# A change to a kernel

A Trainium2 kernel in raw Bass. Each change is traced through the code before it is run; then its result is given, and at the end why.

## The inputs

The reference program's inputs, by name, type and shape:

~~~text
dense_ctx: float32 [2048, 16]
ids: int32 [2048, 40]
tbl_0: float32 [1250, 32]
tbl_1: float32 [1250, 32]
tbl_2: float32 [12500, 32]
tbl_3: float32 [12500, 32]
tbl_4: float32 [1000, 32]
tbl_5: float32 [1250, 32]
tbl_6: float32 [1000, 32]
tbl_7: float32 [125000, 32]
tbl_8: float32 [125000, 32]
tbl_9: float32 [1250, 32]
tbl_10: float32 [12500, 32]
tbl_11: float32 [1000, 32]
tbl_12: float32 [125000, 32]
tbl_13: float32 [1250, 32]
tbl_14: float32 [125000, 32]
tbl_15: float32 [12500, 32]
tbl_16: float32 [125000, 32]
tbl_17: float32 [1000, 32]
tbl_18: float32 [1250, 32]
tbl_19: float32 [12500, 32]
tbl_20: float32 [1000, 32]
tbl_21: float32 [1250, 32]
tbl_22: float32 [1250, 32]
tbl_23: float32 [1000, 32]
tbl_24: float32 [1250, 32]
tbl_25: float32 [1250, 32]
tbl_26: float32 [12500, 32]
tbl_27: float32 [1000, 32]
tbl_28: float32 [125000, 32]
tbl_29: float32 [12500, 32]
tbl_30: float32 [12500, 32]
tbl_31: float32 [1000, 32]
tbl_32: float32 [1250, 32]
tbl_33: float32 [1000, 32]
tbl_34: float32 [1250, 32]
tbl_35: float32 [1000, 32]
tbl_36: float32 [12500, 32]
tbl_37: float32 [1000, 32]
tbl_38: float32 [1250, 32]
tbl_39: float32 [12500, 32]
W_top1: float32 [796, 512]
b_top1: float32 [512]
W_top2: float32 [512, 256]
b_top2: float32 [256]
W_top3: float32 [256, 1]
L0_rec_W: float32 [780, 32, 32]
~~~

## The kernel

This version passes the check below. Parts that the changes do not touch are left out, as marked.

~~~python
from contextlib import ExitStack
import concourse.bass as bass
from concourse import mybir
F32 = mybir.dt.float32
BF16 = mybir.dt.bfloat16
FP16 = mybir.dt.float16
I32 = mybir.dt.int32
U32 = mybir.dt.uint32
ALU = mybir.AluOpType
ACT = mybir.ActivationFunctionType
P = 128
BATCH, FIELDS, E, DENSE = 2048, 40, 32, 16
H1, H2 = 512, 256
B = 512
GROUPS = BATCH // B
ROW_TILES = B // P
FPC = P // E
CHUNKS = FIELDS // FPC
TABLE_ROWS = [1250, 1250, 12500, 12500, 1000, 1250, 1000, 125000, 125000, 1250, 12500, 1000, 125000, 1250, 125000,
              12500, 125000, 1000, 1250, 12500, 1000, 1250, 1250, 1000, 1250, 1250, 12500, 1000, 125000, 12500,
              12500, 1000, 1250, 1000, 1250, 1000, 12500, 1000, 1250, 12500]
HOT = [3, 3, 3, 2]
HOT_CHUNKS = max(HOT)
HOT_IDS = [0, 1, 3]
BY_SIZE = sorted(range(FIELDS), key=lambda f: TABLE_ROWS[f])
ORDER = BY_SIZE[:2 * FPC] + BY_SIZE[3 * FPC:4 * FPC] + BY_SIZE[2 * FPC:3 * FPC] + BY_SIZE[4 * FPC:]
HOT_FIELDS = [f for k in range(HOT_CHUNKS) for f in ORDER[FPC * HOT_IDS[k]:FPC * HOT_IDS[k] + FPC]]
HOT_P = 125
SLICES = [TABLE_ROWS[f] // HOT_P for f in HOT_FIELDS]
assert all(TABLE_ROWS[f] % HOT_P == 0 and TABLE_ROWS[f] <= 2048 for f in HOT_FIELDS)
SLICE_KINDS = sorted(set(SLICES))
PARTS = 3
QUADS = [(c, c_i) for c in range(CHUNKS) for c_i in list(range(c)) + [c] * (c % 2)]
N_QUADS = len(QUADS)
ALL_QUADS = GROUPS * N_QUADS
FIRST_QUADS = [next(q for q in range(N_QUADS) if c in QUADS[q]) for c in range(CHUNKS)]
def is_diagonal(q):
    return QUADS[q][0] == QUADS[q][1]
def unit_of(q, r, s):
    if not is_diagonal(q):
        return r
    return {1: 0, 3: 2, 2: 1 if s < 2 else 3, 0: 3 if s < 2 else 1}[(r - s) % FPC]
def moving_chunk(q, unit):
    return QUADS[q][0] - (1 if is_diagonal(q) and unit < 2 else 0)
def partner_chunk(q, unit):
    return moving_chunk(q, unit) if is_diagonal(q) else QUADS[q][1]
Z_TILES = 7
FIRST_TILE = 3
DENSE_ROW = 16
def z_tile(q):
    return 0 if q < FIRST_TILE else 1 + (q - FIRST_TILE) // 8
TILE_STARTS = [next(q for q in range(N_QUADS) if z_tile(q) == t) for t in range(Z_TILES)]
TILE_ENDS = [max(q for q in range(N_QUADS) if z_tile(q) == t) for t in range(Z_TILES)]
def z_pos(q):
    return q - TILE_STARTS[z_tile(q)]
assert FPC * FIRST_TILE <= DENSE_ROW
SLOTS = 3
PROD_SLOTS = 3
GATHER_SLOTS = 5
E_SLOTS = 14
Z_SLOTS = 14
OH_SLOTS = 6
IDH_SLOTS = 2
N_M1, N_M2 = H1 // P, H2 // P
W_PIECES = [0, 2, 8, 18, 32, N_QUADS]
W_COLS = N_QUADS * P
TURN_LEAD = 2
HOT_LIST = [(g, k) for g in range(GROUPS) for k in range(HOT[g])]
GATHER_LIST = [(g, c) for g in range(GROUPS) for c in range(CHUNKS) if c not in HOT_IDS[:HOT[g]]]
GATHERED_FIELDS = [f for c in range(CHUNKS) if c not in HOT_IDS[:min(HOT)] for f in ORDER[FPC * c:FPC * c + FPC]]
IDS_ROWS = 8 * len(HOT_LIST)
IDS_COLS = FPC * B // 8
WARM_UP = [6, 12, 8]
FIRST_IDS = IDH_SLOTS * FPC
CHUNK_IDS = FPC * ROW_TILES
def hot_slices(c):
    return max(SLICES[FPC * c:FPC * c + FPC])
# ... lines 78 to 90 left out
HOT_STEPS = [("hot", h, kk) for h, (g, c) in enumerate(HOT_LIST) for kk in range(hot_slices(c))]
def slice_no(h, kk):
    return sum(hot_slices(c) for _, c in HOT_LIST[:h]) + kk
def builds(n):
    return sum(len(hot_runs(HOT_LIST[h][1], kk)) for _, h, kk in HOT_STEPS[:n])
def is_last(h, kk):
    return kk == hot_slices(HOT_LIST[h][1]) - 1
def slices_used(n):
    return sum(not is_last(h, kk) for _, h, kk in HOT_STEPS[:n])
def hot_chunk(g, c):
    h = HOT_LIST.index((g, c))
    return [step for step in HOT_STEPS if step[1] == h]
def turn(g, c):
    return [("turn", GATHER_LIST.index((g, c)))]
LAST = GROUPS - 1
EARLY_TILES = {0: [3, 4, 4, 4], LAST: [4, 5, 5, 6]}
def early_tiles(g, m):
    return EARLY_TILES[g][m] if g in EARLY_TILES else 0
def layer1_steps(g, m):
    return [("layer1", g, m, t) for t in range(early_tiles(g, m), Z_TILES)]
def early_steps(g, m):
    return [("early", g, m, t) for t in range(early_tiles(g, m))]
def layer2_steps(g, m):
    return [("layer2", g, m, k) for k in range(N_M1)]
def e_slot(g, c):
    return (g * CHUNKS + c) % E_SLOTS
def z_slot(g, t):
    return (g * Z_TILES + t) % Z_SLOTS
SIDE = [[] for _ in range(ALL_QUADS)]
BEFORE = []
def place(g, first, quads, steps):
    for n, step in enumerate(steps):
        SIDE[g * N_QUADS + first + n * quads // len(steps)].append(step)
    return first + quads
def place_pairs(g, first, pairs, steps):
    for n, step in enumerate(steps):
        SIDE[g * N_QUADS + 2 * (first + n * pairs // len(steps))].append(step)
for _c in range(2):
# ... lines 129 to 139 left out
place_pairs(0, 12, 2, early_steps(0, 0))
place_pairs(0, 14, 2, early_steps(0, 1))
place(0, 31, 1, turn(0, 8))
place_pairs(0, 16, 2, early_steps(0, 2))
place(0, 39, 1, turn(0, 9))
place_pairs(0, 21, 2, early_steps(0, 3))
place(1, 0, 1, turn(1, 2))
place_pairs(1, 1, 2, layer1_steps(0, 0))
place(1, 5, 1, turn(1, 4))
place_pairs(1, 3, 2, layer1_steps(0, 1))
place(1, 9, 1, turn(1, 5))
place_pairs(1, 5, 2, layer1_steps(0, 2))
place(1, 15, 1, turn(1, 6))
place_pairs(1, 8, 3, hot_chunk(2, 0))
place(1, 21, 1, turn(1, 7))
place_pairs(1, 11, 3, hot_chunk(2, 1))
place_pairs(1, 14, 1, layer1_steps(0, 3))
place(1, 29, 1, turn(1, 8))
place_pairs(1, 15, 2, layer2_steps(0, 0))
place_pairs(1, 17, 2, layer2_steps(0, 1))
place(1, 37, 1, turn(1, 9))
place(1, 38, 1, [("layer3", 0)])
place_pairs(1, 20, 5, hot_chunk(2, 2))
for _g in range(2, GROUPS):
    place(_g, 0, 1, turn(_g, 2))
    if HOT[_g] < 3:
        place(_g, 1, 1, turn(_g, 3))
    place_pairs(_g, 1, 2, layer1_steps(_g - 1, 0))
    place(_g, 5, 1, turn(_g, 4))
    place_pairs(_g, 3, 2, layer1_steps(_g - 1, 1))
    place(_g, 9, 1, turn(_g, 5))
    if _g < LAST:
        place_pairs(_g, 5, 3, hot_chunk(_g + 1, 0))
        place(_g, 15, 1, turn(_g, 6))
        place_pairs(_g, 8, 3, layer1_steps(_g - 1, 2))
        place(_g, 21, 1, turn(_g, 7))
        place_pairs(_g, 11, 3, hot_chunk(_g + 1, 1))
        place(_g, 27, 1, turn(_g, 8))
        if HOT[_g + 1] == 3:
            place_pairs(_g, 14, 3, layer1_steps(_g - 1, 3))
            place_pairs(_g, 17, 1, layer2_steps(_g - 1, 0))
            place(_g, 35, 1, turn(_g, 9))
            place_pairs(_g, 18, 1, layer2_steps(_g - 1, 1))
            place(_g, 37, 1, [("layer3", _g - 1)])
            place_pairs(_g, 19, 6, hot_chunk(_g + 1, 2))
        else:
            place_pairs(_g, 14, 4, layer1_steps(_g - 1, 3))
            place(_g, 35, 1, turn(_g, 9))
            place_pairs(_g, 18, 2, layer2_steps(_g - 1, 0))
            place_pairs(_g, 20, 2, layer2_steps(_g - 1, 1))
            place_pairs(_g, 22, 1, [("layer3", _g - 1)])
    else:
        place_pairs(_g, 5, 3, layer1_steps(_g - 1, 2))
        place(_g, 15, 1, turn(_g, 6))
        place_pairs(_g, 8, 3, layer1_steps(_g - 1, 3))
        place(_g, 21, 1, turn(_g, 7))
        place_pairs(_g, 11, 2, layer2_steps(_g - 1, 0))
        place_pairs(_g, 13, 2, layer2_steps(_g - 1, 1))
        place(_g, 29, 1, turn(_g, 8))
        place_pairs(_g, 15, 1, [("layer3", _g - 1)])
        for _m, (_first, _pairs) in enumerate([(16, 2), (18, 2), (20, 2), (22, 3)]):
            place_pairs(_g, _first, _pairs, early_steps(_g, _m))
        place(_g, 35, 1, turn(_g, 9))
def sums_first(n):
    return (n - 1) % N_QUADS in TILE_ENDS or all(step[0] == "turn" for step in SIDE[n])
def quad_of(step):
    return -1 if step in BEFORE else next(n for n in range(ALL_QUADS) if step in SIDE[n])
for _n, (_g, _c) in enumerate(GATHER_LIST):
    assert quad_of(("turn", _n)) < _g * N_QUADS + FIRST_QUADS[_c]
HOT_QUADS = [quad_of(step) for step in HOT_STEPS]
BUILD_QUADS = [0] * len(HOT_STEPS)
for _n in reversed(range(len(HOT_STEPS))):
    _ahead = HOT_QUADS[_n] - 2
    if _n + 1 < len(HOT_STEPS):
        _ahead = min(_ahead, BUILD_QUADS[_n + 1] - 1)
    BUILD_QUADS[_n] = max(_ahead, HOT_QUADS[_n - OH_SLOTS] if _n >= OH_SLOTS else -1, min(HOT_QUADS[_n], 0))
FIRST_EARLY = quad_of(("early", 0, 0, 0))
USES = []
for _step in BEFORE + [s for side in SIDE for s in side]:
    if _step[0] == "turn":
        USES.append(_step)
# ... lines 221 to 224 left out
    elif _step[0] == "layer1" and _step[3] == early_tiles(*_step[1:3]):
# ... lines 226 to 230 left out
USES += [("layer3", LAST)]
def use(*key):
    return USES.index(key)
def use_of(g, c):
    if c in HOT_IDS[:HOT[g]]:
        return use("hot", HOT_LIST.index((g, HOT_IDS.index(c))))
    return use("turn", GATHER_LIST.index((g, c)))
def dlrm_kernel(nc, tables, hot_tables, ids, ids_hot, ids_first, ids_half, dense_t, w_int, w1, b1, w2, b2, w3, out):
    with ExitStack() as ctx:
        def sb(name, shape, dt=F32):
            return ctx.enter_context(nc.sbuf_tensor(name, shape, dt))
        def psum(name, shape):
            return ctx.enter_context(nc.psum_tensor(name, shape, F32))
        def sem(name):
            return ctx.enter_context(nc.semaphore(name))
        w_sb = sb("w_sb", [P, W_COLS])
        e_t = sb("e_t", [P, E_SLOTS, B])
        prod = sb("prod", [P, PROD_SLOTS, FPC, B])
        z_t = sb("z_t", [P, Z_SLOTS, B])
        w1_sb = sb("w1_sb", [P, Z_TILES, H1])
        w2_sb = sb("w2_sb", [P, N_M1, H2])
        w3_sb = sb("w3_sb", [P, N_M2])
        b1_sb = sb("b1_sb", [P, N_M1])
        b2_sb = sb("b2_sb", [P, N_M2])
        h1_sb = sb("h1_sb", [P, N_M1, B])
# ... lines 256 to 272 left out
        shared_ps = psum("shared_ps", [P, B])
# ... lines 274 to 307 left out
        s_ones = sem("s_ones")
        s_w = [sem(f"s_w{i}") for i in range(len(W_PIECES) - 1)]
        s_mlp_w = sem("s_mlp_w")
        s_dense = sem("s_dense")
        s_rows = [sem(f"s_rows{i}") for i in range(GATHER_SLOTS)]
        s_filled = sem("s_filled")
        s_drained = sem("s_drained")
# ... lines 315 to 317 left out
        s_z_out = sem("s_z_out")
        s_mlp = sem("s_mlp")
        s_mlp_sum = sem("s_mlp_sum")
        s_first_relu = sem("s_first_relu")
        s_mlp_relu = sem("s_mlp_relu")
        s_out = sem("s_out")
        def half_banks(n, jj):
            return 2 * ((2 * n + jj // 2) % SLOTS) + jj % 2
# ... lines 326 to 333 left out
        def _(sp):
            def spread_ids(h):
                sp.wait_ge(s_hot, builds(slice_no(h - IDH_SLOTS + 1, 0)))
                sp.dma_start(idh[:, h % IDH_SLOTS, :, :].rearrange("p f b -> p (f b)"),
                             ids_half[h:h + 1, :].to_broadcast([P, FPC * B])).then_inc(s_idh[h % IDH_SLOTS], 16)
            def table(c):
                first, last = table_at(c, 0) * E, table_at(c + 1, 0) * E
                sp.dma_start(z_flat[:, stage_at + first:stage_at + last], hot_tables[:, first:last]).then_inc(
                    s_tab[c], 16)
            def second_half_of_first_table():
                cols = slice(table_at(0, FPC // 2) * E, table_at(1, 0) * E)
                sp.dma_start(z_flat[:, stage_at + cols.start:stage_at + cols.stop], hot_tables[:, cols]).then_inc(
                    s_tab[0], 16)
            def w_piece(i):
                cols = slice(W_PIECES[i] * P, W_PIECES[i + 1] * P)
                sp.dma_start(w_sb[:, cols], w_int[:, cols]).then_inc(s_w[i], 16)
            def dense(g):
                sp.wait_ge(s_z_out, g * Z_TILES + 1)
                sp.dma_start(z_t[DENSE_ROW:DENSE_ROW + DENSE, z_slot(g, 0), :],
                             dense_t[:, g * B:(g + 1) * B]).then_inc(s_dense, 16)
            def result(g):
                sp.wait_ge(s_drained, use("layer3", g) + 1)
                sp.dma_start(out[ROW_TILES * g:ROW_TILES * g + ROW_TILES, :], y_sb[0:P:E, :]).then_inc(s_out, 16)
            sp.dma_start(ids_sb[:, 0:CHUNK_IDS], ids[:, 0:CHUNK_IDS]).then_inc(s_ids, 16)
            second_half_of_first_table()
            sp.dma_start(ids_sb[:, CHUNK_IDS:], ids[:, CHUNK_IDS:]).then_inc(s_ids_rest, 16)
            table(1)
            sp.dma_start(ids_hot_sb[:], ids_hot).then_inc(s_hot_ids, 16)
            w_piece(0)
            for c in range(2, HOT_CHUNKS):
                table(c)
            w_piece(1)
            sp.wait_ge(s_half, 1)
            sp.dma_start(ids_half.rearrange("h (r c) -> (h r) c", r=8), ids_half_sb[:]).then_inc(s_scratch, 16)
            sp.wait_ge(s_scratch, 16)
            spread_ids(2)
            w_piece(2)
# ... lines 371 to 373 left out
                spread_ids(h)
            w_piece(4)
            sp.dma_start(w1_sb[:], w1).then_inc(s_mlp_w, 16)
            sp.dma_start(w2_sb[:], w2).then_inc(s_mlp_w, 16)
            sp.dma_start(w3_sb[:], w3).then_inc(s_mlp_w, 16)
            sp.dma_start(b1_sb[:], b1).then_inc(s_mlp_w, 16)
            sp.dma_start(b2_sb[:], b2).then_inc(s_mlp_w, 16)
            for g in range(GROUPS):
                dense(g)
                for h in range(IDH_SLOTS, len(HOT_LIST)):
                    if HOT_LIST[h - IDH_SLOTS][0] == g + 1:
                        spread_ids(h)
                if g >= 1:
                    result(g - 1)
            result(GROUPS - 1)
            sp.wait_ge(s_out, 16 * GROUPS)
        @block.gpsimd
        def _(pool):
            pool.memset(eye[:], 0.0).then_inc(s_blank, 1)
            pool.wait_ge(s_blank, 1)
            pool.affine_select(out=eye[:], in_=eye[:], compare_op=ALU.not_equal, fill=1.0, base=0,
                               pattern=[[-1, P]], channel_multiplier=1).then_inc(s_eye, 1)
            at = 0
            for slices in SLICE_KINDS:
                pool.iota(row_no_i[:, at:at + slices], pattern=[[1, slices]], base=0,
                          channel_multiplier=slices).then_inc(s_iota, 1)
                at += slices
            pool.wait_ge(s_ids, 16)
            for k, (g, c) in enumerate(GATHER_LIST):
                slot = k % GATHER_SLOTS
                if k == 1:
                    pool.wait_ge(s_ids_rest, 16)
                if k >= GATHER_SLOTS:
                    pool.wait_ge(s_filled, use("turn", k - GATHER_SLOTS) + 1)
                for f in range(FPC):
                    for t in range(ROW_TILES):
                        at = (k * FPC + f) * ROW_TILES + t
                        pool.indirect_dma_start(
                            out=rows[:, slot, t * FPC + f, :], out_offset=None, in_=tables[ORDER[FPC * c + f]],
                            in_offset=bass.IndirectOffsetOnAxis(ap=ids_sb[:, at:at + 1].bitcast(U32), axis=0),
                        ).then_inc(s_rows[slot], 16)
        @block.scalar
        def _(act):
            def side(step):
                if step[0] == "turn":
                    g, c = GATHER_LIST[step[1]]
                    act.wait_ge(s_filled, use(*step) + 1)
                    act.copy(e_t[:, e_slot(g, c), :], shared_ps[:]).then_inc(s_drained, 1)
                if step[0] == "hot" and is_last(step[1], step[2]):
                    g, k = HOT_LIST[step[1]]
                    act.wait_ge(s_filled, use(*step[:2]) + 1)
                    act.copy(e_t[:, e_slot(g, HOT_IDS[k]), :], shared_ps[:]).then_inc(s_drained, 1)
                if step[0] == "early" and step[1:3] != (LAST, 3) and step[3] == early_tiles(*step[1:3]) - 1:
                    act.wait_ge(s_filled, use(*step[:3]) + 1)
                    act.copy(h1_sb[:, step[2], :], shared_ps[:]).then_inc(s_drained, 1)
                if step[0] == "layer1" and step[3] == Z_TILES - 1:
                    _, g, m, _ = step
                    if early_tiles(g, m) > 0:
                        act.wait_ge(s_drained, use("layer1", g, m) + 1)
                        act.activation(h1_sb[:, m, :], h1_sb[:, m, :], ACT.Relu,
                                       bias=b1_sb[:, m:m + 1]).then_inc(s_first_relu, 1)
                    else:
                        act.wait_ge(s_filled, use("layer1", g, m) + 1)
                        act.activation(h1_sb[:, m, :], shared_ps[:], ACT.Relu,
                                       bias=b1_sb[:, m:m + 1]).then_inc(s_drained, 1)
                if step[0] == "layer2" and step[3] == N_M1 - 1:
                    _, g, m, _ = step
                    act.wait_ge(s_filled, use("layer2", g, m) + 1)
                    act.activation(h2_sb[:, m, :], shared_ps[:], ACT.Relu,
                                   bias=b2_sb[:, m:m + 1]).then_inc(s_drained, 1)
                if step[0] == "layer3":
                    g = step[1]
                    act.wait_ge(s_filled, use("layer3", g) + 1)
                    if g >= 1:
                        act.wait_ge(s_out, 16 * g)
                    act.copy(y_sb[:], shared_ps[:, 0:P]).then_inc(s_drained, 1)
            def first_parts(c):
                act.wait_ge(s_tab[c], 16 * (2 if c == 0 else 1))
                act.copy(parts(c, 0), upper_halves(stage_at, c)).then_inc(s_parts, 1)
                act.wait_ge(s_left, c + 1)
                act.copy(parts(c, 1), upper_halves(left_at, c)).then_inc(s_parts, 1)
            def z_out(n):
                g, q = divmod(n, N_QUADS)
                if q in TILE_ENDS:
                    act.wait_ge(s_added, n + 1)
                    act.copy(z_t[:, z_slot(g, TILE_ENDS.index(q)), :], z_ps[:]).then_inc(s_z_out, 1)
# ... lines 460 to 477 left out
                        first_parts(c)
            for n in range(0, ALL_QUADS, 2):
                if n == N_QUADS:
                    act.wait_ge(s_mlp_w, 5 * 16)
                if n >= 1 and sums_first(n):
                    z_out(n - 1)
                for step in SIDE[n]:
                    side(step)
                if n >= 1 and not sums_first(n):
                    z_out(n - 1)
                z_out(n)
                for step in SIDE[n + 1]:
                    side(step)
            z_out(ALL_QUADS - 1)
            for m in range(3):
                act.wait_ge(s_mlp_sum, m + 1)
                act.activation(h1_sb[:, m, :], h1_sb[:, m, :], ACT.Relu,
                               bias=b1_sb[:, m:m + 1]).then_inc(s_mlp_relu, 1)
            act.wait_ge(s_filled, use("early", LAST, 3) + 1)
            act.activation(h1_sb[:, 3, :], tail_layer1_ps(3), ACT.Relu, bias=b1_sb[:, 3:4]).then_inc(s_drained, 1)
            for m in range(N_M2):
                act.wait_ge(s_mlp, N_M1 - 1 + m + 1)
                act.activation(h2_sb[:, m, :], tail_layer2_ps(m), ACT.Relu,
                               bias=b2_sb[:, m:m + 1]).then_inc(s_mlp_relu, 1)
            act.wait_ge(s_filled, use("layer3", LAST) + 1)
            act.wait_ge(s_out, 16 * LAST)
            act.copy(y_sb[:], shared_ps[:, 0:P]).then_inc(s_drained, 1)
        @block.vector
        def _(dve):
# ... lines 507 to 517 left out
            def build(n):
                _, h, kk = HOT_STEPS[n]
                if kk == 0:
                    if h < IDH_SLOTS:
                        dve.wait_ge(s_first_idh, h + 1)
                    else:
                        dve.wait_ge(s_idh[h % IDH_SLOTS], 16 * (h // IDH_SLOTS))
                if n >= OH_SLOTS:
                    _, h_before, kk_before = HOT_STEPS[n - OH_SLOTS]
                    if is_last(h_before, kk_before):
                        dve.wait_ge(s_filled, use("hot", h_before) + 1)
                    else:
                        dve.wait_ge(s_hot_used, slices_used(n - OH_SLOTS + 1))
                for f, fields, slices in hot_runs(HOT_LIST[h][1], kk):
                    at = sum(k for k in SLICE_KINDS if k < slices) + kk
                    dve.tensor_scalar(onehot[:HOT_P, n % OH_SLOTS, f:f + fields, :],
                                      idh[:HOT_P, h % IDH_SLOTS, f:f + fields, :],
                                      row_no[:HOT_P, at:at + 1], None, ALU.is_equal).then_inc(s_hot, 1)
# ... lines 536 to 550 left out
            for n in range(ALL_QUADS):
                g, q = divmod(n, N_QUADS)
                for c in range(CHUNKS):
                    if FIRST_QUADS[c] == q:
                        dve.wait_ge(s_drained, use_of(g, c) + 1)
                dve.wait_ge(s_u, n + 1)
                if n >= PROD_SLOTS:
                    dve.wait_ge(s_added, n - PROD_SLOTS + 1)
                for half in range(2):
                    bank, slot = half_banks(n, 2 * half), e_slot(g, partner_chunk(q, 2 * half))
# ... lines 561 to 563 left out
                for h in range(len(HOT_STEPS)):
                    if BUILD_QUADS[h] == n:
                        build(h)
                for step in SIDE[n]:
                    if step[0] == "layer1" and step[3] == Z_TILES - 1 and early_tiles(*step[1:3]) > 0:
                        _, _, m, _ = step
                        dve.wait_ge(s_filled, use(*step[:3]) + 1)
                        dve.tensor_tensor(h1_sb[:, m, :], shared_ps[:], h1_sb[:, m, :], ALU.add).then_inc(s_drained, 1)
            for m in range(3):
                dve.wait_ge(s_mlp, m + 1)
                dve.wait_ge(s_drained, use("early", LAST, m) + 1)
                dve.tensor_tensor(h1_sb[:, m, :], tail_layer1_ps(m), h1_sb[:, m, :], ALU.add).then_inc(s_mlp_sum, 1)
        @block.tensor
        def _(pe):
# ... lines 578 to 583 left out
            for h in range(IDH_SLOTS):
                if h >= 1:
                    pe.wait_ge(s_first_idh, h)
                for f in range(FPC):
                    k = FPC * h + f
                    mm = pe.matmul(u_ps[:HOT_P, f, :], eye_half[:, k:k + 1].to_broadcast([FIRST_IDS, HOT_P]),
                                   first_ids_half, start=True, stop=True)
                mm.then_inc(s_first_spread, 1)
                for _ in range(WARM_UP[1 + h]):
                    pe.transpose(u_ps[:, 4, 0:P], eye[:], eye[:])
            pe.wait_ge(s_ones, FPC)
            def layer1(ps, g, m, t, start, stop):
                if t == 0:
                    pe.wait_ge(s_dense, 16 * (g + 1))
                pe.wait_ge(s_z_out, g * Z_TILES + t + 1)
                return pe.matmul(ps, w1_sb[:, t, m * P:(m + 1) * P], z_t[:, z_slot(g, t), :],
                                 start=start, stop=stop)
            def layer3(g):
                for k in range(N_M2):
                    for j in range(ROW_TILES):
                        mm = pe.matmul(shared_ps[E * j:E * j + 1, 0:P], w3_sb[:, k:k + 1],
                                       h2_sb[:, k, P * j:P * j + P], start=(k == 0), stop=(k == N_M2 - 1))
                mm.then_inc(s_filled, 1)
            def side(step):
                if step[0] == "hot":
                    _, h, kk = step
                    g, c = HOT_LIST[h]
                    n = slice_no(h, kk)
                    if kk == 0:
                        pe.wait_ge(s_drained, use("hot", h))
                        pe.wait_ge(s_parts, 2 * (c + 1))
                        pe.wait_ge(s_lo, c + 1)
                    pe.wait_ge(s_hot, builds(n + 1))
                    for part in range(PARTS):
                        for f in hot_fields(c, kk):
                            at = (table_at(c, f) + kk) * E
                            mm = pe.matmul(shared_ps[E * f:E * f + E, :], tab[:HOT_P, part, at:at + E],
                                           onehot[:HOT_P, n % OH_SLOTS, f, :], start=(kk == 0 and part == 0),
                                           stop=(kk == SLICES[FPC * c + f] - 1 and part == PARTS - 1))
                    mm.then_inc(s_filled if is_last(h, kk) else s_hot_used, 1)
                if step[0] == "turn":
                    _, k = step
                    slot = k % GATHER_SLOTS
                    pe.wait_ge(s_rows[slot], 16 * ROW_TILES * FPC * (k // GATHER_SLOTS + 1))
                    pe.wait_ge(s_drained, use("turn", k))
                    for t in range(ROW_TILES):
                        mm = pe.transpose(shared_ps[:, t * P:(t + 1) * P], whole_rows[:, slot, t, :], eye[:])
                    mm.then_inc(s_filled, 1)
                if step[0] == "layer1":
                    _, g, m, t = step
                    if t == early_tiles(g, m):
                        pe.wait_ge(s_drained, use("layer1", g, m))
                    mm = layer1(shared_ps[:], g, m, t, t == early_tiles(g, m), t == Z_TILES - 1)
                    if t == Z_TILES - 1:
                        mm.then_inc(s_filled, 1)
                if step[0] == "early":
                    _, g, m, t = step
                    if t == 0:
                        pe.wait_ge(s_drained, use("early", g, m))
                    last = (g, m) != (LAST, 3) and t == early_tiles(g, m) - 1
                    mm = layer1(shared_ps[:], g, m, t, t == 0, last)
                    if last:
                        mm.then_inc(s_filled, 1)
                if step[0] == "layer2":
                    _, g, m, k = step
                    if k == 0:
                        pe.wait_ge(s_drained, use("layer2", g, m))
                        if g == 0:
                            pe.wait_ge(s_first_relu, sum(t > 0 for t in EARLY_TILES[g]))
                    mm = pe.matmul(shared_ps[:], w2_sb[:, k, m * P:(m + 1) * P], h1_sb[:, k, :],
                                   start=(k == 0), stop=(k == N_M1 - 1))
                    if k == N_M1 - 1:
                        mm.then_inc(s_filled, 1)
                if step[0] == "layer3":
                    pe.wait_ge(s_drained, use("layer3", step[1]))
                    layer3(step[1])
            def multiply(n):
                g, q = divmod(n, N_QUADS)
                if n in W_PIECES[:-1]:
                    pe.wait_ge(s_w[W_PIECES.index(n)], 16)
                for c in range(CHUNKS):
                    if FIRST_QUADS[c] == q:
                        pe.wait_ge(s_drained, use_of(g, c) + 1)
                if n >= 1:
                    pe.wait_ge(s_prod, 2 * n - 1)
                if is_diagonal(q):
                    for r in range(FPC):
                        for s in range(FPC):
                            unit = unit_of(q, r, s)
                            mm = pe.matmul(u_ps[E * s:E * s + E, half_banks(n, unit), :],
                                           w_sb[E * r:E * r + E, q * P + E * s:q * P + E * s + E],
                                           e_t[E * r:E * r + E, e_slot(g, moving_chunk(q, unit)), :],
                                           start=True, stop=True)
                else:
                    for r in range(FPC):
                        mm = pe.matmul(u_ps[:, half_banks(n, r), :], w_sb[E * r:E * r + E, q * P:(q + 1) * P],
                                       e_t[E * r:E * r + E, e_slot(g, QUADS[q][0]), :], start=True, stop=True)
                mm.then_inc(s_u, 1)
            def add(n):
                g, q = divmod(n, N_QUADS)
                t = z_tile(q)
                pe.wait_ge(s_prod, 2 * n + 2)
                if q in TILE_STARTS and g * Z_TILES + t > 0:
                    pe.wait_ge(s_z_out, g * Z_TILES + t)
                pos = z_pos(q)
                for unit in range(FPC):
                    mm = pe.matmul(z_ps[E * unit:E * unit + E, :],
                                   ones[:, E - FPC - FPC * pos:2 * E - FPC - FPC * pos],
                                   prod[:, n % PROD_SLOTS, unit, :], start=(pos == 0), stop=(q in TILE_ENDS))
                mm.then_inc(s_added, 1)
            for step in BEFORE:
                side(step)
            for n in range(0, ALL_QUADS, 2):
                multiply(n)
                if n == FIRST_EARLY:
                    pe.wait_ge(s_mlp_w, 5 * 16)
                if n >= 1 and sums_first(n):
                    add(n - 1)
                for step in SIDE[n]:
# ... lines 703 to 707 left out
                for step in SIDE[n + 1]:
                    side(step)
            def tail_layer1(m, t):
                mm = layer1(tail_layer1_ps(m), LAST, m, t, m < 3 and t == EARLY_TILES[LAST][m], t == Z_TILES - 1)
                if t == Z_TILES - 1:
                    mm.then_inc(s_filled if m == 3 else s_mlp, 1)
            for m in range(2):
                for t in range(EARLY_TILES[LAST][m], Z_TILES - 1):
                    tail_layer1(m, t)
            add(ALL_QUADS - 1)
            for t in range(EARLY_TILES[LAST][2], Z_TILES - 1):
                tail_layer1(2, t)
            for m in range(N_M1):
                tail_layer1(m, Z_TILES - 1)
            for k in range(N_M1):
                if k == 3:
                    pe.wait_ge(s_drained, use("early", LAST, 3) + 1)
                else:
                    pe.wait_ge(s_mlp_relu, k + 1)
                for m in range(N_M2):
                    mm = pe.matmul(tail_layer2_ps(m), w2_sb[:, k, m * P:(m + 1) * P], h1_sb[:, k, :],
                                   start=(k == 0), stop=(k == N_M1 - 1))
                    if k == N_M1 - 1:
                        mm.then_inc(s_mlp, 1)
            pe.wait_ge(s_mlp_relu, N_M1 - 1 + N_M2)
            layer3(LAST)
def pair_index(i, j):
    return i * FIELDS - i * (i + 1) // 2 + j - i - 1
NO_PAIR = FIELDS * (FIELDS - 1) // 2
# ... lines 737 to 739 left out
def pair_of(q, r, s):
    j, i = fields_of(q, r, s)
    return pair_index(min(i, j), max(i, j)) if i != j else NO_PAIR
# ... lines 743 to 745 left out
def z_row_sources():
    none = NO_PAIR + DENSE
    source = [[none] * Z_TILES for _ in range(P)]
    for q in range(N_QUADS):
        for r in range(FPC):
            for s in range(FPC):
                k = pair_of(q, r, s)
                source[E * unit_of(q, r, s) + FPC * z_pos(q) + s][z_tile(q)] = k if k < NO_PAIR else none
    for d in range(DENSE):
        source[DENSE_ROW + d][0] = NO_PAIR + d
    return source
def kernel(**inputs):
    import numpy as np
    import concourse.bacc as bacc
    from concourse.bass_utils import run_bass_kernel_spmd
    x = {k: np.asarray(v) for k, v in inputs.items()}
    w = np.concatenate([x["L0_rec_W"], np.zeros((1, E, E), np.float32)])
    w = np.concatenate([w, w.swapaxes(1, 2)])
    which = np.array([[[pair_of(q, r, s) + (NO_PAIR + 1) * is_turned(q, r, s) for s in range(FPC)]
                       for q in range(N_QUADS)] for r in range(FPC)])
    w = w[which].transpose(0, 4, 1, 2, 3).reshape(P, W_COLS)
    w1 = np.concatenate([x["W_top1"], np.zeros((1, H1), np.float32)])[np.array(z_row_sources())]
    def fields(c):
        return ORDER[FPC * c:FPC * c + FPC]
    arrays = {
        "ids": np.stack([x["ids"][g * B:(g + 1) * B, fields(c)] for g, c in GATHER_LIST]).reshape(
            len(GATHER_LIST), ROW_TILES, P, FPC).transpose(2, 0, 3, 1).reshape(P, -1),
        "ids_hot": np.stack([x["ids"][g * B:(g + 1) * B, fields(HOT_IDS[k])].T for g, k in HOT_LIST]).reshape(
            IDS_ROWS, IDS_COLS),
        "hot_tables": np.pad(np.concatenate([x[f"tbl_{f}"].reshape(HOT_P, -1) for f in HOT_FIELDS], axis=1),
                             ((0, P - HOT_P), (0, 0))),
        "ids_first": x["ids"][:B, ORDER[:FIRST_IDS]].T,
        "dense_t": x["dense_ctx"].T,
        "w_int": w,
        "w1": w1,
        "b1": x["b_top1"].reshape(H1 // P, P).T,
        "w2": x["W_top2"].reshape(H1 // P, P, H2).transpose(1, 0, 2),
        "b2": x["b_top2"].reshape(H2 // P, P).T,
        "w3": x["W_top3"].reshape(H2 // P, P).T,
    }
    for f in GATHERED_FIELDS:
        arrays[f"tbl_{f}"] = x[f"tbl_{f}"]
    arrays = {k: np.ascontiguousarray(v) for k, v in arrays.items()}
    nc = bacc.Bacc("TRN2", target_bir_lowering=False, num_devices=1)
    ap = {k: nc.dram_tensor(k, a.shape, mybir.dt.from_np(a.dtype), kind="ExternalInput").ap()
          for k, a in arrays.items()}
    ids_half = nc.dram_tensor("ids_half", (len(HOT_LIST), FPC * B), FP16).ap()
    y = nc.dram_tensor("y", (GROUPS * ROW_TILES, P), F32, kind="ExternalOutput").ap()
    tables = {f: ap[f"tbl_{f}"] for f in GATHERED_FIELDS}
    dlrm_kernel(nc, tables, ap["hot_tables"], ap["ids"], ap["ids_hot"], ap["ids_first"], ids_half, ap["dense_t"], ap["w_int"],
                ap["w1"], ap["b1"], ap["w2"], ap["b2"], ap["w3"], y)
    r = run_bass_kernel_spmd(nc, [arrays], core_ids=[0])
    return r.results[0]["y"].reshape(BATCH, 1)
~~~

## The check

Each version is built for the chip and then run in the instruction-level simulator with its race detector on. The run must end, and the outputs must be finite and agree with the reference within bounds. A version can fail by a data race, a semaphore race, a deadlock, NaN or inf, wrong values, a read of memory that it has not written, or a refusal by the build. The simulator fills memory that was never written with NaN and refuses most reads of bytes that still belong to an earlier tile. The race detector takes semaphore waits and drains, with what follows from them, as order. Queue order serves between TensorE's matmuls and transposes, except in the row-tile case below; on another engine it does not order a compute instruction's write after an earlier compute instruction's read, whatever the distance. It also counts as data races, when nothing orders them, two engines on one PSUM bank and 32-partition quadrant, reads included; two matmuls from different row tiles of one tiling mode into one bank and quadrant; and two Pool instructions in which different Q7 cores both read or both write the same 16 partitions, the cores being counted from each operand's start partition. A wait on an engine's compute instruction covers its earlier compute instructions. Most reads of SBUF or PSUM bytes last written under another tensor's name are refused, padding included.

## Change 1, to the kernel above

~~~diff
--- before.py
+++ after.py
@@ -30,7 +30,13 @@
 assert all(TABLE_ROWS[f] % HOT_P == 0 and TABLE_ROWS[f] <= 2048 for f in HOT_FIELDS)
 SLICE_KINDS = sorted(set(SLICES))
 PARTS = 3
-QUADS = [(c, c_i) for c in range(CHUNKS) for c_i in list(range(c)) + [c] * (c % 2)]
+DIAGONAL_AT = {1: 1, 3: 1, 5: 3, 7: 3, 9: 9}
+QUADS = []
+for _c in range(CHUNKS):
+    _partners = list(range(_c))
+    if _c in DIAGONAL_AT:
+        _partners.insert(DIAGONAL_AT[_c], _c)
+    QUADS += [(_c, _c_i) for _c_i in _partners]
 N_QUADS = len(QUADS)
 ALL_QUADS = GROUPS * N_QUADS
 FIRST_QUADS = [next(q for q in range(N_QUADS) if c in QUADS[q]) for c in range(CHUNKS)]
@@ -45,20 +51,26 @@
 def partner_chunk(q, unit):
     return moving_chunk(q, unit) if is_diagonal(q) else QUADS[q][1]
 Z_TILES = 7
-FIRST_TILE = 3
-DENSE_ROW = 16
+TILE_QUADS = 8
 def z_tile(q):
-    return 0 if q < FIRST_TILE else 1 + (q - FIRST_TILE) // 8
+    return q // TILE_QUADS
 TILE_STARTS = [next(q for q in range(N_QUADS) if z_tile(q) == t) for t in range(Z_TILES)]
 TILE_ENDS = [max(q for q in range(N_QUADS) if z_tile(q) == t) for t in range(Z_TILES)]
 def z_pos(q):
     return q - TILE_STARTS[z_tile(q)]
-assert FPC * FIRST_TILE <= DENSE_ROW
+DENSE_RUNS = [(z_tile(q), E * unit_of(q, s, s) + FPC * z_pos(q) + s)
+              for q in range(TILE_STARTS[-1]) if is_diagonal(q) for s in range(0, FPC, 2)]
+DENSE_TILES = sorted({t for t, _ in DENSE_RUNS})
+assert 2 * len(DENSE_RUNS) == DENSE
+REST = E // FPC
+REST_TILE = Z_TILES - 1
+assert FPC * (N_QUADS - TILE_STARTS[REST_TILE]) == REST
 SLOTS = 3
 PROD_SLOTS = 3
 GATHER_SLOTS = 5
 E_SLOTS = 14
 Z_SLOTS = 14
+REST_SLOT, SPREAD_SLOT = 12, 13
 OH_SLOTS = 6
 IDH_SLOTS = 2
 N_M1, N_M2 = H1 // P, H2 // P
@@ -103,11 +115,19 @@
 def turn(g, c):
     return [("turn", GATHER_LIST.index((g, c)))]
 LAST = GROUPS - 1
-EARLY_TILES = {0: [3, 4, 4, 4], LAST: [4, 5, 5, 6]}
+EARLY_TILES = {0: [3, 3, 4, 5], LAST: [4, 4, 5, 5]}
 def early_tiles(g, m):
     return EARLY_TILES[g][m] if g in EARLY_TILES else 0
+RESTS = {}
+for _g in range(1, GROUPS):
+    for _m, _q in enumerate([q for q in range(N_QUADS) if is_diagonal(q)][1:4 if _g < LAST else 3]):
+        RESTS[_g * N_QUADS + _q] = (_g - 1, _m)
+def layer1_tiles(g, m):
+    return Z_TILES - ((g, m) in RESTS.values())
 def layer1_steps(g, m):
-    return [("layer1", g, m, t) for t in range(early_tiles(g, m), Z_TILES)]
+    return [("layer1", g, m, t) for t in range(early_tiles(g, m), layer1_tiles(g, m))]
+def rest_quad(g, m):
+    return next(n for n in RESTS if RESTS[n] == (g, m))
 def early_steps(g, m):
     return [("early", g, m, t) for t in range(early_tiles(g, m))]
 def layer2_steps(g, m):
@@ -115,7 +135,7 @@
 def e_slot(g, c):
     return (g * CHUNKS + c) % E_SLOTS
 def z_slot(g, t):
-    return (g * Z_TILES + t) % Z_SLOTS
+    return REST_SLOT if t == REST_TILE else (g * REST_TILE + t) % REST_SLOT
 SIDE = [[] for _ in range(ALL_QUADS)]
 BEFORE = []
 def place(g, first, quads, steps):
@@ -140,66 +160,59 @@
 place_pairs(0, 12, 2, early_steps(0, 0))
 place_pairs(0, 14, 2, early_steps(0, 1))
 place(0, 31, 1, turn(0, 8))
-place_pairs(0, 16, 2, early_steps(0, 2))
+place_pairs(0, 17, 2, early_steps(0, 2))
 place(0, 39, 1, turn(0, 9))
-place_pairs(0, 21, 2, early_steps(0, 3))
+place_pairs(0, 20, 3, early_steps(0, 3))
 place(1, 0, 1, turn(1, 2))
 place_pairs(1, 1, 2, layer1_steps(0, 0))
 place(1, 5, 1, turn(1, 4))
-place_pairs(1, 3, 2, layer1_steps(0, 1))
-place(1, 9, 1, turn(1, 5))
-place_pairs(1, 5, 2, layer1_steps(0, 2))
+place_pairs(1, 3, 3, hot_chunk(2, 0))
+place(1, 11, 1, turn(1, 5))
+place_pairs(1, 6, 2, layer1_steps(0, 1))
 place(1, 15, 1, turn(1, 6))
-place_pairs(1, 8, 3, hot_chunk(2, 0))
+place_pairs(1, 8, 3, hot_chunk(2, 1))
 place(1, 21, 1, turn(1, 7))
-place_pairs(1, 11, 3, hot_chunk(2, 1))
-place_pairs(1, 14, 1, layer1_steps(0, 3))
+place_pairs(1, 12, 1, layer1_steps(0, 2))
 place(1, 29, 1, turn(1, 8))
-place_pairs(1, 15, 2, layer2_steps(0, 0))
-place_pairs(1, 17, 2, layer2_steps(0, 1))
-place(1, 37, 1, turn(1, 9))
-place(1, 38, 1, [("layer3", 0)])
+place_pairs(1, 15, 1, layer1_steps(0, 3))
+place_pairs(1, 16, 2, layer2_steps(0, 0))
+place_pairs(1, 18, 2, layer2_steps(0, 1))
+place(1, 38, 1, turn(1, 9))
+place(1, 39, 1, [("layer3", 0)])
 place_pairs(1, 20, 5, hot_chunk(2, 2))
-for _g in range(2, GROUPS):
-    place(_g, 0, 1, turn(_g, 2))
-    if HOT[_g] < 3:
-        place(_g, 1, 1, turn(_g, 3))
-    place_pairs(_g, 1, 2, layer1_steps(_g - 1, 0))
-    place(_g, 5, 1, turn(_g, 4))
-    place_pairs(_g, 3, 2, layer1_steps(_g - 1, 1))
-    place(_g, 9, 1, turn(_g, 5))
-    if _g < LAST:
-        place_pairs(_g, 5, 3, hot_chunk(_g + 1, 0))
-        place(_g, 15, 1, turn(_g, 6))
-        place_pairs(_g, 8, 3, layer1_steps(_g - 1, 2))
-        place(_g, 21, 1, turn(_g, 7))
-        place_pairs(_g, 11, 3, hot_chunk(_g + 1, 1))
-        place(_g, 27, 1, turn(_g, 8))
-        if HOT[_g + 1] == 3:
-            place_pairs(_g, 14, 3, layer1_steps(_g - 1, 3))
-            place_pairs(_g, 17, 1, layer2_steps(_g - 1, 0))
-            place(_g, 35, 1, turn(_g, 9))
-            place_pairs(_g, 18, 1, layer2_steps(_g - 1, 1))
-            place(_g, 37, 1, [("layer3", _g - 1)])
-            place_pairs(_g, 19, 6, hot_chunk(_g + 1, 2))
-        else:
-            place_pairs(_g, 14, 4, layer1_steps(_g - 1, 3))
-            place(_g, 35, 1, turn(_g, 9))
-            place_pairs(_g, 18, 2, layer2_steps(_g - 1, 0))
-            place_pairs(_g, 20, 2, layer2_steps(_g - 1, 1))
-            place_pairs(_g, 22, 1, [("layer3", _g - 1)])
-    else:
-        place_pairs(_g, 5, 3, layer1_steps(_g - 1, 2))
-        place(_g, 15, 1, turn(_g, 6))
-        place_pairs(_g, 8, 3, layer1_steps(_g - 1, 3))
-        place(_g, 21, 1, turn(_g, 7))
-        place_pairs(_g, 11, 2, layer2_steps(_g - 1, 0))
-        place_pairs(_g, 13, 2, layer2_steps(_g - 1, 1))
-        place(_g, 29, 1, turn(_g, 8))
-        place_pairs(_g, 15, 1, [("layer3", _g - 1)])
-        for _m, (_first, _pairs) in enumerate([(16, 2), (18, 2), (20, 2), (22, 3)]):
-            place_pairs(_g, _first, _pairs, early_steps(_g, _m))
-        place(_g, 35, 1, turn(_g, 9))
+place(2, 0, 1, turn(2, 2))
+place_pairs(2, 1, 2, layer1_steps(1, 0))
+place(2, 5, 1, turn(2, 4))
+place_pairs(2, 3, 2, hot_chunk(3, 0))
+place(2, 9, 1, turn(2, 5))
+place_pairs(2, 5, 3, layer1_steps(1, 1))
+place(2, 15, 1, turn(2, 6))
+place_pairs(2, 8, 3, hot_chunk(3, 1))
+place(2, 21, 1, turn(2, 7))
+place_pairs(2, 11, 3, layer1_steps(1, 2))
+place(2, 29, 1, turn(2, 8))
+place_pairs(2, 15, 4, layer1_steps(1, 3))
+place(2, 37, 1, turn(2, 9))
+place_pairs(2, 19, 2, layer2_steps(1, 0))
+place_pairs(2, 21, 2, layer2_steps(1, 1))
+place_pairs(2, 23, 1, [("layer3", 1)])
+place(3, 0, 1, turn(3, 2))
+place(3, 1, 1, turn(3, 3))
+place_pairs(3, 1, 2, layer1_steps(2, 0))
+place(3, 5, 1, turn(3, 4))
+place_pairs(3, 3, 2, layer1_steps(2, 2))
+place(3, 9, 1, turn(3, 5))
+place_pairs(3, 5, 3, layer1_steps(2, 1))
+place(3, 15, 1, turn(3, 6))
+place_pairs(3, 8, 3, layer1_steps(2, 3))
+place(3, 21, 1, turn(3, 7))
+place_pairs(3, 11, 2, layer2_steps(2, 0))
+place_pairs(3, 13, 2, layer2_steps(2, 1))
+place(3, 29, 1, turn(3, 8))
+place_pairs(3, 15, 1, [("layer3", 2)])
+for _m, (_first, _pairs) in enumerate([(16, 2), (18, 2), (20, 2), (22, 3)]):
+    place_pairs(3, _first, _pairs, early_steps(3, _m))
+place(3, 35, 1, turn(3, 9))
 def sums_first(n):
     return (n - 1) % N_QUADS in TILE_ENDS or all(step[0] == "turn" for step in SIDE[n])
 def quad_of(step):
@@ -214,6 +227,8 @@
         _ahead = min(_ahead, BUILD_QUADS[_n + 1] - 1)
     BUILD_QUADS[_n] = max(_ahead, HOT_QUADS[_n - OH_SLOTS] if _n >= OH_SLOTS else -1, min(HOT_QUADS[_n], 0))
 FIRST_EARLY = quad_of(("early", 0, 0, 0))
+for _n, (_g, _m) in RESTS.items():
+    assert all(quad_of(step) < _n for step in layer1_steps(_g, _m))
 USES = []
 for _step in BEFORE + [s for side in SIDE for s in side]:
     if _step[0] == "turn":
@@ -235,7 +250,8 @@
     if c in HOT_IDS[:HOT[g]]:
         return use("hot", HOT_LIST.index((g, HOT_IDS.index(c))))
     return use("turn", GATHER_LIST.index((g, c)))
-def dlrm_kernel(nc, tables, hot_tables, ids, ids_hot, ids_first, ids_half, dense_t, w_int, w1, b1, w2, b2, w3, out):
+def dlrm_kernel(nc, tables, hot_tables, ids, ids_hot, ids_first, ids_half, dense_t, w_int, w1, w1_rest, b1, w2, b2,
+                w3, out):
     with ExitStack() as ctx:
         def sb(name, shape, dt=F32):
             return ctx.enter_context(nc.sbuf_tensor(name, shape, dt))
@@ -248,6 +264,7 @@
         prod = sb("prod", [P, PROD_SLOTS, FPC, B])
         z_t = sb("z_t", [P, Z_SLOTS, B])
         w1_sb = sb("w1_sb", [P, Z_TILES, H1])
+        w1_rest_sb = sb("w1_rest_sb", [P, N_M1 * E])
         w2_sb = sb("w2_sb", [P, N_M1, H2])
         w3_sb = sb("w3_sb", [P, N_M2])
         b1_sb = sb("b1_sb", [P, N_M1])
@@ -308,7 +325,8 @@
         s_ones = sem("s_ones")
         s_w = [sem(f"s_w{i}") for i in range(len(W_PIECES) - 1)]
         s_mlp_w = sem("s_mlp_w")
-        s_dense = sem("s_dense")
+        s_dense = {t: sem(f"s_dense{t}") for t in DENSE_TILES}
+        s_rest = sem("s_rest")
         s_rows = [sem(f"s_rows{i}") for i in range(GATHER_SLOTS)]
         s_filled = sem("s_filled")
         s_drained = sem("s_drained")
@@ -347,10 +365,20 @@
             def w_piece(i):
                 cols = slice(W_PIECES[i] * P, W_PIECES[i + 1] * P)
                 sp.dma_start(w_sb[:, cols], w_int[:, cols]).then_inc(s_w[i], 16)
-            def dense(g):
-                sp.wait_ge(s_z_out, g * Z_TILES + 1)
-                sp.dma_start(z_t[DENSE_ROW:DENSE_ROW + DENSE, z_slot(g, 0), :],
-                             dense_t[:, g * B:(g + 1) * B]).then_inc(s_dense, 16)
+            def dense(g, t):
+                sp.wait_ge(s_z_out, g * Z_TILES + t + 1)
+                for i, (tile, row) in enumerate(DENSE_RUNS):
+                    if tile == t:
+                        sp.dma_start(z_t[row:row + 2, z_slot(g, t), :],
+                                     dense_t[2 * i:2 * i + 2, g * B:(g + 1) * B]).then_inc(s_dense[t], 16)
+            def spread_rest(g):
+                sp.wait_ge(s_z_out, (g + 1) * Z_TILES)
+                if g >= 1:
+                    sp.wait_ge(s_filled, max(use("layer1", g - 1, m) for n, (_, m) in RESTS.items() if n // N_QUADS == g) + 1)
+                for r in range(FPC):
+                    for u in range(FPC):
+                        sp.dma_start(z_t[E * r + REST * u:E * r + REST * u + REST, SPREAD_SLOT, :],
+                                     z_t[E * u:E * u + REST, REST_SLOT, :]).then_inc(s_rest, 16)
             def result(g):
                 sp.wait_ge(s_drained, use("layer3", g) + 1)
                 sp.dma_start(out[ROW_TILES * g:ROW_TILES * g + ROW_TILES, :], y_sb[0:P:E, :]).then_inc(s_out, 16)
@@ -374,17 +402,24 @@
                 spread_ids(h)
             w_piece(4)
             sp.dma_start(w1_sb[:], w1).then_inc(s_mlp_w, 16)
+            sp.dma_start(w1_rest_sb[:], w1_rest).then_inc(s_mlp_w, 16)
             sp.dma_start(w2_sb[:], w2).then_inc(s_mlp_w, 16)
             sp.dma_start(w3_sb[:], w3).then_inc(s_mlp_w, 16)
             sp.dma_start(b1_sb[:], b1).then_inc(s_mlp_w, 16)
             sp.dma_start(b2_sb[:], b2).then_inc(s_mlp_w, 16)
             for g in range(GROUPS):
-                dense(g)
-                for h in range(IDH_SLOTS, len(HOT_LIST)):
-                    if HOT_LIST[h - IDH_SLOTS][0] == g + 1:
-                        spread_ids(h)
+                dense(g, DENSE_TILES[0])
+                spreads = [h for h in range(IDH_SLOTS, len(HOT_LIST)) if HOT_LIST[h - IDH_SLOTS][0] == g + 1]
+                for h in spreads[:2]:
+                    spread_ids(h)
+                for t in DENSE_TILES[1:]:
+                    dense(g, t)
+                for h in spreads[2:]:
+                    spread_ids(h)
                 if g >= 1:
                     result(g - 1)
+                if g < LAST:
+                    spread_rest(g)
             result(GROUPS - 1)
             sp.wait_ge(s_out, 16 * GROUPS)
         @block.gpsimd
@@ -426,7 +461,7 @@
                 if step[0] == "early" and step[1:3] != (LAST, 3) and step[3] == early_tiles(*step[1:3]) - 1:
                     act.wait_ge(s_filled, use(*step[:3]) + 1)
                     act.copy(h1_sb[:, step[2], :], shared_ps[:]).then_inc(s_drained, 1)
-                if step[0] == "layer1" and step[3] == Z_TILES - 1:
+                if step[0] == "layer1" and step[3] == layer1_tiles(*step[1:3]) - 1:
                     _, g, m, _ = step
                     if early_tiles(g, m) > 0:
                         act.wait_ge(s_drained, use("layer1", g, m) + 1)
@@ -478,7 +513,7 @@
                         first_parts(c)
             for n in range(0, ALL_QUADS, 2):
                 if n == N_QUADS:
-                    act.wait_ge(s_mlp_w, 5 * 16)
+                    act.wait_ge(s_mlp_w, 6 * 16)
                 if n >= 1 and sums_first(n):
                     z_out(n - 1)
                 for step in SIDE[n]:
@@ -565,7 +600,7 @@
                     if BUILD_QUADS[h] == n:
                         build(h)
                 for step in SIDE[n]:
-                    if step[0] == "layer1" and step[3] == Z_TILES - 1 and early_tiles(*step[1:3]) > 0:
+                    if step[0] == "layer1" and step[3] == layer1_tiles(*step[1:3]) - 1 and early_tiles(*step[1:3]) > 0:
                         _, _, m, _ = step
                         dve.wait_ge(s_filled, use(*step[:3]) + 1)
                         dve.tensor_tensor(h1_sb[:, m, :], shared_ps[:], h1_sb[:, m, :], ALU.add).then_inc(s_drained, 1)
@@ -593,8 +628,8 @@
                     pe.transpose(u_ps[:, 4, 0:P], eye[:], eye[:])
             pe.wait_ge(s_ones, FPC)
             def layer1(ps, g, m, t, start, stop):
-                if t == 0:
-                    pe.wait_ge(s_dense, 16 * (g + 1))
+                if t in DENSE_TILES:
+                    pe.wait_ge(s_dense[t], 16 * sum(tile == t for tile, _ in DENSE_RUNS) * (g + 1))
                 pe.wait_ge(s_z_out, g * Z_TILES + t + 1)
                 return pe.matmul(ps, w1_sb[:, t, m * P:(m + 1) * P], z_t[:, z_slot(g, t), :],
                                  start=start, stop=stop)
@@ -666,9 +701,18 @@
                         pe.wait_ge(s_drained, use_of(g, c) + 1)
                 if n >= 1:
                     pe.wait_ge(s_prod, 2 * n - 1)
+                if n in RESTS:
+                    pe.wait_ge(s_rest, 16 * FPC * FPC * (RESTS[n][0] + 1))
+                    for r in range(FPC):
+                        m = RESTS[n][1]
+                        mm = pe.matmul(shared_ps[E * r:E * r + E, :], w1_rest_sb[E * r:E * r + E, E * m:E * m + E],
+                                       z_t[E * r:E * r + E, SPREAD_SLOT, :], start=False, stop=True)
+                    mm.then_inc(s_filled, 1)
                 if is_diagonal(q):
                     for r in range(FPC):
                         for s in range(FPC):
+                            if n in RESTS and r == s:
+                                continue
                             unit = unit_of(q, r, s)
                             mm = pe.matmul(u_ps[E * s:E * s + E, half_banks(n, unit), :],
                                            w_sb[E * r:E * r + E, q * P + E * s:q * P + E * s + E],
@@ -696,7 +740,7 @@
             for n in range(0, ALL_QUADS, 2):
                 multiply(n)
                 if n == FIRST_EARLY:
-                    pe.wait_ge(s_mlp_w, 5 * 16)
+                    pe.wait_ge(s_mlp_w, 6 * 16)
                 if n >= 1 and sums_first(n):
                     add(n - 1)
                 for step in SIDE[n]:
@@ -751,8 +795,10 @@
             for s in range(FPC):
                 k = pair_of(q, r, s)
                 source[E * unit_of(q, r, s) + FPC * z_pos(q) + s][z_tile(q)] = k if k < NO_PAIR else none
-    for d in range(DENSE):
-        source[DENSE_ROW + d][0] = NO_PAIR + d
+    for i, (t, row) in enumerate(DENSE_RUNS):
+        for d in range(2):
+            assert source[row + d][t] == none
+            source[row + d][t] = NO_PAIR + 2 * i + d
     return source
 def kernel(**inputs):
     import numpy as np
@@ -765,6 +811,7 @@
                        for q in range(N_QUADS)] for r in range(FPC)])
     w = w[which].transpose(0, 4, 1, 2, 3).reshape(P, W_COLS)
     w1 = np.concatenate([x["W_top1"], np.zeros((1, H1), np.float32)])[np.array(z_row_sources())]
+    w1_rest = w1[:, REST_TILE, :].reshape(FPC, E, H1)[:, :REST].reshape(E, N_M1, FPC, E).transpose(2, 0, 1, 3).reshape(P, -1)
     def fields(c):
         return ORDER[FPC * c:FPC * c + FPC]
     arrays = {
@@ -778,6 +825,7 @@
         "dense_t": x["dense_ctx"].T,
         "w_int": w,
         "w1": w1,
+        "w1_rest": w1_rest,
         "b1": x["b_top1"].reshape(H1 // P, P).T,
         "w2": x["W_top2"].reshape(H1 // P, P, H2).transpose(1, 0, 2),
         "b2": x["b_top2"].reshape(H2 // P, P).T,
@@ -793,6 +841,6 @@
     y = nc.dram_tensor("y", (GROUPS * ROW_TILES, P), F32, kind="ExternalOutput").ap()
     tables = {f: ap[f"tbl_{f}"] for f in GATHERED_FIELDS}
     dlrm_kernel(nc, tables, ap["hot_tables"], ap["ids"], ap["ids_hot"], ap["ids_first"], ids_half, ap["dense_t"], ap["w_int"],
-                ap["w1"], ap["b1"], ap["w2"], ap["b2"], ap["w3"], y)
+                ap["w1"], ap["w1_rest"], ap["b1"], ap["w2"], ap["b2"], ap["w3"], y)
     r = run_bass_kernel_spmd(nc, [arrays], core_ids=[0])
     return r.results[0]["y"].reshape(BATCH, 1)
~~~

### Trace

1. Hunks in order.
- `QUADS` moves the diagonals through `DIAGONAL_AT`.
- z tiles become eight quads each. Dense rows go to `DENSE_RUNS`, and `REST`, `REST_TILE`, `REST_SLOT` and `SPREAD_SLOT` appear.
- `EARLY_TILES` changes. `RESTS`, `layer1_tiles` and `rest_quad` are new, and `layer1_steps` is shortened.
- `z_slot` becomes twelve rotating slots plus slot 12 for tile 6.
- The `place` schedule of `SIDE` is rewritten for groups 0 to 3, with an assert on `RESTS`.
- `w1_rest_sb`, the `s_dense` dictionary and `s_rest` are added.
- SP: `dense(g, t)`, `spread_rest`, one more `s_mlp_w` load (6 * 16), and a reordered group loop.
- ACT and DVE: the last layer1 step is tested with `layer1_tiles(...) - 1`.
- PE: the `s_dense[t]` waits, the rest matmuls into `shared_ps` inside `multiply`, and the skipped r == s units.
- Host: dense sources and `w1_rest`.

2. Quad numbers. Chunks 1 to 9 start at 0, 2, 4, 8, 12, 18, 24, 32, 40. Diagonals fall at 1, 4+1=5, 12+3=15, 24+3=27, 40+9=49. `N_QUADS` stays 50. `TILE_ENDS` is 7, 15, 23, 31, 39, 47, 49. Tile 6 holds quads 48 and 49, so 4*2 = 8 = `REST`, and that assert holds.

3. Dense rows. For s=0 `unit_of(q,s,s)` is 3, for s=2 it is 1. Quad 1 gives rows 100 and 38, quad 5 gives 116 and 54 (tile 0). Quad 15 gives 124 and 62 (tile 1), quad 27 gives 108 and 46 (tile 3). That is 8 runs of 2 rows = 16. Each pair is a same-field row, so `assert source[row + d][t] == none` holds. `s_dense[0]` counts 64 per group, the others 32, matching `sum(tile == t ...)`.

4. Do the skipped r == s units leave NaN? Quads 55, 65 and so on leave stale `u_ps` values of earlier quads in those quadrants. They are finite, and the z rows they yield are overwritten by the dense DMAs after `s_z_out`. No NaN arises here.

5. Rest matmul legality. `shared_ps[E*r:E*r+E]` takes row tile r into quadrant r, so no two row tiles meet in one quadrant. Operands start at 32r in both SBUF tensors. `start=False` accumulates onto the bits set by the layer1 group's `start=True`; the Trainium skill's PSUM page states that a matmul without `first_mm` adds where the bit is set. `w1_rest_sb` is covered by the wait for all six `s_mlp_w` loads.

6. Does another step write `shared_ps` between a layer1 group and its rest? `RESTS` is {55:(0,0), 65:(0,1), 77:(0,2), 105:(1,0), 115:(1,1), 127:(1,2), 155:(2,0), 165:(2,1)}. In group 1, layer1(0,0) sits at n=52, 52, 54 with turn(1,4) in `SIDE[55]`; layer1(0,1) at 62, 62, 64; layer1(0,2), by `place_pairs(1, 12, 1, ...)`, has both steps at 50+24=74. `SIDE[75]` to `SIDE[77]` are empty, and turn(1,8) is at 79. The pair loop's middle lines are left out, but `SIDE[n+1]` comes last. Nothing intervenes.

7. Slots. Group 0 uses 0 to 5 and group 1 uses 6 to 11; group 2 reuses 0 to 5 from its quad 7 on, after the group 0 reads. `SPREAD_SLOT` is rewritten only after `s_filled` of the previous rests. Slot 12 is rewritten at n=99, after PE has waited `s_rest` at 55, which reaches ACT through `s_added`. These are ordered.

8. Who waits for a rest, and what does the rest need? For group 0 early tiles exist, so DVE runs, inside `for step in SIDE[n]`, `dve.wait_ge(s_filled, use(*step[:3]) + 1)` when `step[3] == layer1_tiles(*step[1:3]) - 1`, i.e. t = 5. The increment now comes only from `mm.then_inc(s_filled, 1)` in `multiply(rest quad)`.
- m=0: DVE waits at n=54 after products of 54. PE issues multiply(55), which needs `s_prod >= 2*55-1 = 109`; DVE has reached 110. It passes.
- m=1: DVE waits at n=64; multiply(65) needs 129, available 130. It passes.
- m=2: DVE waits at n=74, but the rest is in multiply(77). DVE's `s_prod` stands at 2*75 = 150.

9. Follow m=2. PE passes multiply(75) (needs 149) and add(74) (needs 150). At n=76, multiply(76) runs `pe.wait_ge(s_prod, 2 * n - 1)`, which is 151. That is the first half of quad 75's product. DVE handles quad 75 only after leaving `SIDE[74]`, and there it waits for `s_filled` of use("layer1", 0, 2). PE posts that in multiply(77), behind multiply(76). The half-product lines are left out, but two increments per quad follow from the printed waits 2n-1 and 2n+2, and they lie in the loop before `SIDE[n]`.

10. Can anything else supply that `s_filled` count? Steps after n=74 on PE all queue behind the same point; layer1 t=5 itself adds nothing, since the increment in `side` needs `t == Z_TILES - 1`. ACT is also stuck at `SIDE[74]` on `s_drained`, which DVE would raise. `rest_quad` is defined but no printed line calls it, so the DVE add is not moved to 77. The cycle PE, DVE, PE is closed on every schedule. The assert `quad_of(step) < _n` (74 < 77) does not exclude it.

11. Groups 1 and 2 have no DVE add. ACT waits at 104, 114, 126 for rests at 105, 115, 127, each in the same pair, and at 154 and 164 likewise. Those would not close a cycle.

12. The tail. `EARLY_TILES[LAST][3]` is now 5, so early steps cover tiles 0 to 4 for m=3. The printed tail gives m=3 only `tail_layer1(m, Z_TILES - 1)`, tile 6. Tile 5 (quads 40 to 47) is never added for m=3 in the last group, so values there would be wrong. It is met only after n=199.

13. Weighing. The wait of step 9 is met in group 1 at n=74 to 76, certain on every schedule; the missing tile of step 12 lies far behind it. No race was found before that point. The forecast is a deadlock: PE waiting for `s_prod >= 151`, DVE for `s_filled` of layer1(0,2).

Verdict before the run: it deadlocks (chance of passing: 2 in 100).

### Result

The version deadlocked.

~~~text
DeadlockException: Deadlock detected!
simulate(): machine quiescent with 50 timeline(s) still parked — deadlock:
  core 0 I-1037: parked on SemWait { wait: SyncWait { sync_type: semaphore, id: 141, ant_name: Some("s_filled"), wait_mode: sem_ge_imm, wait_value: Some(28), wait_reg: None }, receive_overhead_ns: 8 }
  core 0 I-125: parked on SemWait { wait: SyncWait { sync_type: semaphore, id: 146, ant_name: Some("s_z_out"), wait_mode: sem_ge_imm, wait_value: Some(11), wait_reg: None }, receive_overhead_ns: 0 }
  core 0 I-1721: parked on SemWait { wait: SyncWait { sync_type: semaphore, id: 142, ant_name: Some("s_drained"), wait_mode: sem_ge_imm, wait_value: Some(27), wait_reg: None }, receive_overhead_ns: 8 }
[cut]
~~~

## Trying a fix

Steps 8 to 10 found it. In the cut message, `s_drained` >= 27 is likely ACT's wait in `SIDE[74]`, 28 likely Pool's on turn(1,8), 11 likely SP's `dense(1, 3)`. DVE's add belongs at quad 77. Step 12's missing tile 5 joins the tail.

~~~diff
--- before.py
+++ after.py
@@ -600,8 +600,10 @@
                     if BUILD_QUADS[h] == n:
                         build(h)
-                for step in SIDE[n]:
-                    if step[0] == "layer1" and step[3] == layer1_tiles(*step[1:3]) - 1 and early_tiles(*step[1:3]) > 0:
-                        _, _, m, _ = step
-                        dve.wait_ge(s_filled, use(*step[:3]) + 1)
+                sums = [step[1:3] for step in SIDE[n] if step[0] == "layer1" and step[3] == Z_TILES - 1]
+                if n in RESTS:
+                    sums.append(RESTS[n])
+                for sum_g, m in sums:
+                    if early_tiles(sum_g, m) > 0:
+                        dve.wait_ge(s_filled, use("layer1", sum_g, m) + 1)
                         dve.tensor_tensor(h1_sb[:, m, :], shared_ps[:], h1_sb[:, m, :], ALU.add).then_inc(s_drained, 1)
             for m in range(3):
@@ -760,6 +762,7 @@
                     tail_layer1(m, t)
             add(ALL_QUADS - 1)
-            for t in range(EARLY_TILES[LAST][2], Z_TILES - 1):
-                tail_layer1(2, t)
+            for m in range(2, N_M1):
+                for t in range(EARLY_TILES[LAST][m], Z_TILES - 1):
+                    tail_layer1(m, t)
             for m in range(N_M1):
                 tail_layer1(m, Z_TILES - 1)
~~~

At quads 55, 65 and 77 DVE now adds after that quad's products, so `multiply(77)` gets its 153 and posts the rest. ACT's wait in `SIDE[74]` spans no tile end before 81, so it closes no new cycle. The tail adds tile 5 for m=3 into the open group, likely `shared_ps`. The remaining risk is what the deadlock hid: later groups' slots and spreads, and left-out lines. These counts agree on paper, so a pass is likelier than not. Chance of passing: 83 in 100.

The patched version passed the check.

The run confirms that the simulator now ends the kernel with right values and reports no race; the patched version was not run on a chip. The two hunks ran together, so neither is proven alone. The patch cures the fault and keeps the rest matmuls in their quads. ACT still waits at `SIDE[74]`, where its wait could move to quad 76. That the tail's matmuls for m=3 go to `shared_ps` was a guess at a left-out line.

## Why change 1 failed

The rule comes from the code: a wait must not precede work that its producer needs. Before the change layer1's last tile was issued in the same `SIDE[n]` in which DVE waited, and before it PE needed nothing from DVE but work that precedes that wait.

The tail has a second rule: it has to start at the tile where the early steps stop. With six early tiles for m=3, only tile 6 was left.

A chip would hang too, since the engines synchronize only through semaphores.

The trace in hindsight. The forecast was right. Steps 8 and 9 decided it, and their counts hold. Step 9 rested partly on the left-out half-product lines and step 6 on the left-out middle of the pair loop. Step 3's assert claim depends on `fields_of`. The printed part of the message shows no wait on `s_prod`, so PE's side of the cycle rests on the code.

Step 12's second fault is in the code, but the failing version never reached it. The patched version adds that tile.

To carry over. When a change moves the last increment of a group to a later point in one engine's queue, check every wait for it: list what the producer still needs before that point and whether the waiting engine supplies it, itself or through another engine, only after its wait.
